# A change to a kernel

A Trainium2 kernel in raw Bass. Each change is traced through the code before it is run; then its result is given, and at the end why.

## The inputs

From the reference program:

~~~python
kernel_name = 'mk_flamingo_gated_d1_seqx_r4_9ecc74'
~~~

The reference program's inputs, by name, type and shape:

~~~text
x: float32 [16, 128, 512]
ctx_2048: float32 [16, 128, 512]
g_xattn: float32 [1]
g_ffn: float32 [1]
L0_xattn_Wq: float32 [128, 128]
L0_xattn_bq: float32 [128]
L0_xattn_Wk: float32 [128, 128]
L0_xattn_bk: float32 [128]
L0_xattn_Wv: float32 [128, 128]
L0_xattn_bv: float32 [128]
L0_xattn_Wo: float32 [128, 128]
L0_xattn_bo: float32 [128]
L0_ffn_gate_up_packed: int32 [2816, 64]
L0_ffn_gate_up_scales: float16 [4, 2816]
L0_ffn_down_packed: int32 [512, 176]
L0_ffn_down_scales: float16 [11, 512]
~~~

## The kernel

This version passes the check below. Parts that the changes do not touch are left out, as marked.

~~~python
from contextlib import ExitStack
import numpy as np
import concourse.bass as bass
from concourse import mybir
ALU = mybir.AluOpType
ACT = mybir.ActivationFunctionType
AXIS_X = mybir.AxisListType.X
F32 = mybir.dt.float32
F32R = mybir.dt.float32r
BF16 = mybir.dt.bfloat16
F16 = mybir.dt.float16
FP8E3 = mybir.dt.float8e3
U32 = mybir.dt.uint32
P = 128
B = 16
T = 512
HEADS = 8
KC = P // HEADS
ROT = KC // 2
KT = T // P
INNER = 1408
IT = INNER // P
GU = 2 * INNER // P
LN_EPS = 1e-5
RMS_EPS = 1e-6
SCORE_SCALE = KC ** -0.5
STACK = 64
PARTS = 3
MAX_ROWS = 2
OFF = -200.0
QUAD = 4
GROUP = 4
GU_WORDS, DN_WORDS = GU * T // 8, KT * INNER // 8
WORDS = GU_WORDS + DN_WORDS
PIECES = (slice(0, GU_WORDS // 2), slice(GU_WORDS // 2, GU_WORDS), slice(GU_WORDS, WORDS))
UNITS = 4
RING = 3
TILES = HEADS * KT
PER_SLOT = TILES // (UNITS * QUAD)
HALF_LOADS = 10
SPLIT_STORES = 2
def score_tiles(unit, slot):
    ahead, n = (2, 0) if unit == UNITS - 1 else (1, unit + 1)
    first = (n * QUAD + slot) * PER_SLOT
    return ahead, list(range(first, first + PER_SLOT))
def bank_before(at, n):
    return at - (RING if n >= RING else TILES - max(m for m in range(TILES) if m % RING == n) + n)
def turn_of(b, p):
    return b // 2 if isinstance(b, int) else (b - p) // 2
def attend(nc, d, keep):
    with ExitStack() as ctx:
        sb = lambda name, shape, dt: ctx.enter_context(nc.sbuf_tensor(name, shape, dt))
        ps = lambda name, shape, dt: ctx.enter_context(nc.psum_tensor(name, shape, dt))
        sem = lambda name: ctx.enter_context(nc.semaphore(name))
        two = range(2)
        halves = (slice(0, P // 2), slice(P // 2, P))
        wq, wk, wv = (sb(n, [P, P], F32) for n in ("wq", "wk", "wv"))
        bias = sb("qk_bias", [P, 2], F32)
# ... lines 59 to 74 left out
        v_ones = [sb(f"v_ones{p}", [P, KT, HEADS, 2 * KC], F32) for p in two]
        x_res = keep["x_res"]
        probs = [sb(f"probs{p}", [P, QUAD, 2, T], F32) for p in two]
        row_max = [sb(f"row_max{p}", [P, HEADS, KT], F32) for p in two]
        neg_max = [sb(f"neg_max{p}", [HEADS * KT, MAX_ROWS, P], F32R) for p in two]
        sums_of = sb("pv_sb", [P, T], F32)
        scale_of = sb("scale_of", [P, T], F32)
        heads_out = sb("heads_out", [P, T], F32)
        quad_out1 = sb("quad_out1", [P, T], F32)
        other_rows = sb("other_rows", [P, 2], F32)
        attn = sb("attn", [P, T], F32)
        wo = sb("wo", [P, P], F32)
        bias_o, gate_bias = sb("bias_o", [P, 1], F32), sb("gate_bias", [P, 1], F32)
        gate_in = sb("gate_in", [P, 2], F32)
        part_a, part_b = (sb(n, [P, WORDS], U32) for n in ("part_a", "part_b"))
        packed, sign = (probs[p][:].rearrange("p h k t -> p (h k t)").bitcast(U32)[:, 0:WORDS] for p in two)
        gu_sc16 = sb("gu_sc16", [KT * GU, P], F16)
        dn_sc16 = sb("dn_sc16", [IT * KT, P], F16)
        gu_sc32 = sb("gu_sc32", [KT * GU, P], F32)
        dn_sc32 = sb("dn_sc32", [IT * KT, P], F32)
        st_ps = [ps(f"st_ps{r}", [P, T], F32) for r in range(RING)]
        s_ps = [ps(f"s_ps{r}", [P, T], F32) for r in range(RING)]
        pv_ps = ps("pv_ps", [P, T], F32)
        first_banks = [(st_ps[0], st_ps[1]), (st_ps[2], s_ps[0]), (st_ps[0], st_ps[1])]
        misc_ps = ps("misc_ps", [P, T], F32)
        gates_in = sem("gates_in")
        weights_in = sem("weights_in")
        const_in = sem("const_in")
        packed_in = [sem(f"packed_in_{piece}") for piece in ("gate", "up", "down")]
        scales_in = sem("scales_in")
        bits = sem("bits")
        scales_f32 = sem("scales_f32")
        scales_t = sem("scales_t")
# ... lines 108 to 125 left out
        rotated = sem("rotated")
        heads = sem("heads1")
        rests = sem("rests1")
        stored = [sem(f"stored{p}") for p in two]
# ... lines 130 to 155 left out
        WEIGHTS, CONSTS, BLANKS = 16 * 3, 16 * 8, 4
        CONSTS_BIAS, CONSTS_ONES, CONSTS_ALL = 5, 7, 8
        half = IT // 2
        parts_of_values = [(vals, rows, part_of, piece, odd) for odd in two for vals, rows, part_of, piece in (
            (keep["gu_vals"], slice(0, half), IT, 0), (keep["gu_vals"], slice(half, IT), IT, 0),
            (keep["gu_vals"], slice(IT, IT + half), IT, 1), (keep["gu_vals"], slice(IT + half, GU), IT, 1),
            (keep["dn_vals"], slice(0, KT // 2), KT, 2), (keep["dn_vals"], slice(KT // 2, KT), KT, 2))]
        starting = lambda b, n: isinstance(b, int) and b < n
        with nc.Block() as block:
            def load_inputs(sp, b, p):
                sp.dma_start(xt[p][:], d["x"][bass.ds(b, 1)].rearrange("a p t -> (a p) t")).then_inc(loaded[p], 16)
                sp.dma_start(ct[p][:], d["ctx"][bass.ds(b, 1)].rearrange("a p t -> (a p) t")).then_inc(loaded[p], 16)
            def load_cv(sp, b):
                sp.dma_start(cv[:], d["ctx"][bass.ds(b, 1)].rearrange("a p t -> (a p) t")).then_inc(cv_in, 16)
            def store_split(sp, b, p):
                sp.wait_ge(rests, 2 * b + 2)
                for w in two:
                    rows = keep["qk_dram"][bass.ds(b, 1), :, :, w * ROT:(w + 1) * ROT].rearrange("a q h c s t -> (a q h) c (s t)")
                    sp.dma_start(rows, split[p][:, w].bitcast(F32).rearrange("p s t -> p (s t)")).then_inc(stored[p], 16)
            def load_half(sp, b, p, h):
                sp.wait_ge(stored[p], turn_of(b, p) * 16 * SPLIT_STORES + 16 * SPLIT_STORES)
                slots = slice(2 * h, 2 * h + 2)
                both = slice(0, 2 * KC)
                for stack, which, parts in ((q_stack, 0, ((0, 1, both), (2 * KC, 1, slice(0, 2 * KC, 2)))),
# ... lines 180 to 182 left out
                    for odd in two:
                        for row, step, take in parts:
# ... lines 185 to 187 left out
                            if which == 0:
                                rows = rows.rearrange("c (j two) t -> c j two t", two=2)[:, :, odd, :]
                            sp.dma_start(rows[:, slots, :], src[odd, take, slots, :]).then_inc(half_in[p][h], 16)
            def load_max(sp, b, p):
                sp.wait_ge(max_neg, b + 1)
                for r in range(MAX_ROWS):
                    row = P - MAX_ROWS + r
                    sp.dma_start(q_stack[p][row:row + 1, :, :].bitcast(F32).rearrange("a h t -> a (h t)"),
                                 neg_max[p][:, r, :].bitcast(F32)).then_inc(max_in[p], 16)
            def load_x(sp, b, p):
                sp.dma_start(x_res[p][:], d["x"][bass.ds(b, 1)].rearrange("a p t -> (a p) t")).then_inc(x_in[p], 16)
            def store_x(sp, b, p):
                sp.wait_ge(x_ok, b + 1)
                sp.dma_start(keep["x_dram"][bass.ds(b, 1)].rearrange("a p t -> (a p) t"), x_res[p][:]).then_inc(x_stored[p], 16)
            def sync_step(sp, b, p, left):
                if left and not starting(b, 1):
                    sp.wait_ge(st_done, b * TILES)
                    load_half(sp, b + 1, 1 - p, 1)
                if left:
                    sp.wait_ge(v_done, b + 1)
                    load_cv(sp, b + 1)
                if left >= 4:
                    sp.wait_ge(pass_done, b + 3)
                    load_inputs(sp, b + 4, p)
                if not starting(b, 2):
                    store_x(sp, b - 2, p)
                if left >= 2:
                    sp.wait_ge(st_done, b * TILES + TILES // 2)
                    load_half(sp, b + 2, p, 0)
                if left >= 3:
                    store_split(sp, b + 3, 1 - p)
                if not starting(b, 2):
                    sp.wait_ge(x_stored[p], turn_of(b, p) * 16)
                    load_x(sp, b, p)
                if left:
                    load_max(sp, b + 1, 1 - p)
            @block.sync
            def _(sp):
                load_inputs(sp, 0, 0)
                for n, name in enumerate(("g_xattn", "g_ffn")):
                    sp.dma_start(gate_in[:, n:n + 1], d[name].rearrange("(a n) -> a n", a=1).to_broadcast([P, 1])).then_inc(gates_in, 16)
                for out, name in ((wq, "wqT"), (wk, "wkT"), (bias, "qk_bias")):
                    sp.dma_start(out[:], d[name]).then_inc(weights_in, 16)
                load_inputs(sp, 1, 1)
                for out, name in ((cos, "cos"), (sin, "sin"), (wv, "wvT"), (keep["ident"], "ident"),
                                  (wo, "woT"), (other_rows, "other_rows")):
                    sp.dma_start(out[:], d[name]).then_inc(const_in, 16)
                sp.dma_start(bias_v[:], d["bv"].rearrange("(a n) -> a n", a=1).to_broadcast([P, P])).then_inc(const_in, 16)
                sp.dma_start(bias_o[:], d["bo"].rearrange("(p a) -> p a", a=1)).then_inc(const_in, 16)
                load_cv(sp, 0)
                for n in range(2):
                    rows = slice(n * INNER, (n + 1) * INNER)
                    sp.dma_start(packed[:, PIECES[n]].rearrange("p (t w) -> p t w", t=IT),
                                 d["gate_up_packed"][rows, :].rearrange("(t p) w -> p t w", p=P)).then_inc(packed_in[n], 16)
                sp.dma_start(packed[:, PIECES[2]].rearrange("p (t w) -> p t w", t=KT),
                             d["down_packed"].rearrange("(t p) w -> p t w", p=P)).then_inc(packed_in[2], 16)
                sp.dma_start(gu_sc16[:], d["gate_up_scales"].rearrange("g (t o) -> (g t) o", o=P)).then_inc(scales_in, 16)
                sp.dma_start(dn_sc16[:], d["down_scales"].rearrange("g (t o) -> (g t) o", o=P)).then_inc(scales_in, 16)
                for b in two:
                    sp.wait_ge(pass_done, b + 1)
                    load_inputs(sp, b + 2, b)
                sp.wait_ge(blank, BLANKS)
                store_split(sp, 0, 0)
                for h in two:
                    load_half(sp, 0, 0, h)
                store_split(sp, 1, 1)
                for h in two:
                    load_half(sp, 1, 1, h)
                store_split(sp, 2, 0)
                for b in two:
                    load_x(sp, b, b)
                load_max(sp, 0, 0)
                for b in two:
                    sync_step(sp, b, b, B - 1 - b)
                with sp.Fori(1, B // 2 - 2) as i:
                    for p in two:
                        sync_step(sp, i * 2 + p, p, 4)
                for b in range(B - 4, B):
                    sync_step(sp, b, b % 2, B - 1 - b)
                for b in (B - 2, B - 1):
                    store_x(sp, b, b % 2)
            def project_rot(pe, n, p, out):
                pe.wait_ge(normed, n + 1)
                pe.wait_ge(loaded[p], turn_of(n, p) * 32 + 32)
                for rows, w, x in ((halves[0], wq, xn), (halves[1], wk, ct)):
                    last = nc.tensor.matmul(out[rows], w[:, halves[0]], x[p][:], start=True, stop=True)
                last.then_inc(rot_done, 1)
            def project_pass(pe, n, p, out):
                for rows, w, x in ((halves[0], wq, xn), (halves[1], wk, ct)):
                    last = nc.tensor.matmul(out[rows], w[:, halves[1]], x[p][:], start=True, stop=True)
                last.then_inc(pass_done, 1)
            def project_v(pe, b):
                pe.wait_ge(cv_in, b * 16 + 16)
                for k in range(KT):
                    last = nc.tensor.matmul(misc_ps[:, k * P:(k + 1) * P], cv[:, k * P:(k + 1) * P], wv[:], start=True, stop=True)
                last.then_inc(v_done, 1)
            def score(pe, b, p, tiles):
                rows = slice(0, P - MAX_ROWS)
                for n in tiles:
                    head, qt = n // KT, n % KT
                    at = b * TILES + n
                    if n % (TILES // 2) == 0:
                        pe.wait_ge(half_in[p][n // (TILES // 2)], turn_of(b, p) * 16 * HALF_LOADS + 16 * HALF_LOADS)
                    if not (starting(b, 1) and n < RING):
                        pe.wait_ge(maxed, bank_before(at, n) + 1)
                    nc.tensor.matmul(s_ps[n % RING][:], q_stack[p][rows, head, qt * P:(qt + 1) * P],
                                     k_stack[p][rows, head // 2, :], start=True, stop=True).then_inc(scored, 1)
            def turn_max(pe, b, p):
                pe.wait_ge(maxed, b * TILES + TILES)
                pe.wait_ge(v_ready, b + 1)
                nc.tensor.transpose(misc_ps[0:HEADS * KT, 0:P], row_max[p][:].rearrange("p h k -> p (h k)"),
                                    keep["ident"][:]).then_inc(max_turned, 1)
            def values(pe, b, p, half, part):
                quad = half // 2
                at = b * UNITS + half
                kt = 2 * (half % 2) + part
                if part == 0:
                    pe.wait_ge(expd, (at + 1) * 2 * QUAD)
                    if half == 0:
                        pe.wait_ge(v_ready, b + 1)
# ... lines 308 to 314 left out
            def mix(pe, b):
                pe.wait_ge(quad_done, b * 2 + 2)
                nc.tensor.matmul(misc_ps[:], wo[:], heads_out[:], start=True, stop=True).then_inc(mixed, 1)
            def misc_free(pe, b):
                if starting(b, 2):
                    pe.wait_ge(max_neg, b + 1)
                else:
                    pe.wait_ge(attn_ok, b - 1)
            def tensor_step(pe, b, p, left):
                for unit in range(UNITS):
                    for slot in range(QUAD):
# ... lines 326 to 332 left out
                        for k in range(2):
                            n = 2 * (unit * QUAD + slot) + k
                            if not (starting(b, 1) and n < RING):
                                pe.wait_ge(expd, bank_before(b * TILES + n, n) + 1)
                            kt = 2 * (unit % 2) + k
                            nc.tensor.matmul(st_ps[n % RING][:], k_stack[p][:, head // 2, kt * P:(kt + 1) * P],
                                             q_stack[p][:, head, :], start=True, stop=True).then_inc(st_done, 1)
                        score(pe, b + ahead, (p + ahead) % 2, tiles[1:])
                        if unit == UNITS - 1 and slot == 0 and left:
                            turn_max(pe, b + 1, 1 - p)
                        if slot % 2 and unit:
                            values(pe, b, p, unit - 1, slot // 2)
                        elif slot % 2 and not starting(b, 1):
                            values(pe, b - 1, 1 - p, UNITS - 1, slot // 2)
                        if unit == 0 and slot == 1 and left >= 3:
                            misc_free(pe, b)
                            project_rot(pe, b + 3, 1 - p, misc_ps)
                        if unit == 1 and slot == 0 and left >= 3:
                            pe.wait_ge(biased, 2 * b + 7)
                            project_pass(pe, b + 3, 1 - p, misc_ps)
                        if unit == 2 and slot == 0 and left:
                            if left >= 3:
                                pe.wait_ge(heads, 2 * b + 7)
                            else:
                                misc_free(pe, b)
                            project_v(pe, b + 1)
                        if unit == 3 and slot == 2 and not starting(b, 1):
                            if left:
                                pe.wait_ge(max_neg, b + 2)
                            else:
                                misc_free(pe, b)
                            mix(pe, b - 1)
            @block.tensor
            def _(pe):
                pe.wait_ge(weights_in, WEIGHTS)
                for n in range(3):
                    if n == 2:
                        pe.wait_ge(const_in, CONSTS)
                        project_v(pe, 0)
                        pe.wait_ge(heads, 1)
                    project_rot(pe, n, n % 2, first_banks[n][0])
                    project_pass(pe, n, n % 2, first_banks[n][1])
                pe.wait_ge(scales_f32, 2)
                nc.tensor.transpose(pv_ps[:, 0:KT * GU], gu_sc32[:], keep["ident"][0:KT * GU, 0:KT * GU]).then_inc(scales_t, 1)
                nc.tensor.transpose(pv_ps[:, KT * GU:KT * GU + IT * KT], dn_sc32[:],
                                    keep["ident"][0:IT * KT, 0:IT * KT]).then_inc(scales_t, 1)
                pe.wait_ge(heads, 5)
                score(pe, 0, 0, range(TILES))
                turn_max(pe, 0, 0)
                score(pe, 1, 1, range(TILES // UNITS))
                pe.wait_ge(scales_ok, 2)
                for b in two:
                    tensor_step(pe, b, b, B - 1 - b)
                with pe.Fori(1, B // 2 - 2) as i:
                    for p in two:
                        tensor_step(pe, i * 2 + p, p, 4)
                for b in range(B - 4, B):
                    tensor_step(pe, b, b % 2, B - 1 - b)
                for part in range(2):
                    values(pe, B - 1, 1, UNITS - 1, part)
                pe.wait_ge(attn_ok, B - 1)
                mix(pe, B - 1)
            def inverse_dev(act, n, p):
                act.wait_ge(stat, n * 2 + 2)
                nc.scalar.activation(rstd[p][:, 0:1], moments[p][:, 1:2], ACT.Ln, bias=eps[:]).then_inc(var_log, 1)
                act.wait_ge(var_log, n + 1)
                nc.scalar.activation(rstd[p][:, 1:2], rstd[p][:, 0:1], ACT.Exp, scale=-0.5).then_inc(dev, 1)
            def bias_rot(act, n, p, rot_ps):
                act.wait_ge(rot_done, n + 1)
                nc.scalar.activation(proj[p][:, 0], rot_ps, ACT.Identity, bias=bias[:, 0:1], scale=scale[:]).then_inc(biased, 1)
            def bias_pass(act, n, p, pass_ps):
                act.wait_ge(pass_done, n + 1)
                if not starting(n, 2):
                    act.wait_ge(rests, n * 2 - 3)
                nc.scalar.activation(proj[p][:, 1], pass_ps, ACT.Identity, bias=bias[:, 1:2], scale=scale[:]).then_inc(biased, 1)
            def head_pass(act, n, p, pass_ps):
                if not starting(n, 2):
                    act.wait_ge(stored[p], turn_of(n, p) * 16 * SPLIT_STORES)
                nc.scalar.activation(split[p][:, 1, 0], pass_ps, ACT.Identity, bias=bias[:, 1:2], scale=scale[:]).then_inc(heads, 1)
            def head_rot(act, n, p):
                act.wait_ge(rotated, n + 1)
                nc.scalar.activation(split[p][:, 0, 0], swap[p][:], ACT.Copy).then_inc(heads, 1)
            def quad_out(act, b, quad):
                act.wait_ge(pv_done, b * UNITS + 2 * quad + 2)
                if not (starting(b, 1) and quad == 0):
                    act.wait_ge(quad_done, b * 2 + quad)
                nc.scalar.activation(sums_of[:], pv_ps[:], ACT.Copy).then_inc(pv_out, 1)
            def quad_inverse(act, b, quad):
                act.wait_ge(sums_up, b * 2 + quad + 1)
                nc.scalar.activation(scale_of[:], scale_of[:], ACT.Ln).then_inc(logs, 1)
                act.wait_ge(logs, b * 2 + quad + 1)
                nc.scalar.activation(scale_of[:], scale_of[:], ACT.Exp, bias=other_rows[:, quad:quad + 1], scale=-1.0).then_inc(inverses, 1)
            def gate(act, b):
                act.wait_ge(mixed, b + 1)
                if not starting(b, 1):
                    act.wait_ge(x_ok, b)
                nc.scalar.activation(attn[:], misc_ps[:], ACT.Identity, bias=gate_bias[:], scale=keep["gates"][:, 0:1]).then_inc(attn_ok, 1)
            def scalar_step(act, b, p, left):
                first = starting(b, 1)
                for unit in range(UNITS):
                    done = (b - 1, 1) if unit == 1 else (b, 0)
                    for slot in range(QUAD):
                        if slot == 0 and unit % 2 and not (first and unit == 1):
                            quad_out(act, *done)
                        for k in range(2):
                            n = 2 * (unit * QUAD + slot) + k
                            act.wait_ge(st_done, b * TILES + n + 1)
                            if slot == 0 and k == 0 and not (first and unit < 2):
                                act.wait_ge(pv_done, b * UNITS + unit - 1)
                            nc.scalar.activation(probs[unit % 2][:, slot, k], st_ps[n % RING][:], ACT.Exp).then_inc(expd, 1)
                        if left >= 3:
                            if unit == 0 and slot == 2:
                                bias_rot(act, b + 3, 1 - p, misc_ps[:])
                            if unit == 1 and slot == 1:
                                bias_pass(act, b + 3, 1 - p, misc_ps[:])
                            if unit == 1 and slot == 2:
                                head_pass(act, b + 3, 1 - p, misc_ps[:])
                            if unit == 2 and slot == 0:
                                head_rot(act, b + 3, 1 - p)
                        if left >= 4 and unit == 2 and slot == 1:
                            inverse_dev(act, b + 4, p)
                        if slot == (3 if unit == 1 else 2) and unit % 2 and not (first and unit == 1):
                            quad_inverse(act, *done)
                        if slot == 3 and unit == 3 and not first:
                            gate(act, b - 1)
            @block.scalar
            def _(act):
# ... lines 460 to 463 left out
                for n in range(3):
                    bias_rot(act, n, n % 2, first_banks[n][0][:])
                    bias_pass(act, n, n % 2, first_banks[n][1][:])
                    head_pass(act, n, n % 2, first_banks[n][1][:])
                    head_rot(act, n, n % 2)
                    if n < 2:
                        inverse_dev(act, n + 2, n)
                    if n == 1:
                        act.wait_ge(scales_in, 32)
                        nc.scalar.activation(gu_sc32[:], gu_sc16[:], ACT.Copy, scale=4.0).then_inc(scales_f32, 1)
                        nc.scalar.activation(dn_sc32[:], dn_sc16[:], ACT.Copy, scale=4.0).then_inc(scales_f32, 1)
                act.wait_ge(gates_in, 32)
                nc.scalar.activation(keep["gates"][:], gate_in[:], ACT.Tanh).then_inc(gated, 1)
                nc.scalar.preload_act_table_set("natural_log_exp_and_others")
                act.wait_ge(consts, CONSTS_ALL)
                act.wait_ge(bits, 6 * len(PIECES))
                for b in two:
                    scalar_step(act, b, b, B - 1 - b)
                with act.Fori(1, B // 2 - 2) as i:
                    for p in two:
                        scalar_step(act, i * 2 + p, p, 4)
                for b in range(B - 4, B):
                    scalar_step(act, b, b % 2, B - 1 - b)
                quad_out(act, B - 1, 1)
                quad_inverse(act, B - 1, 1)
                gate(act, B - 1)
            def quad_scale(engine, tensor_tensor, b, quad):
                engine.wait_ge(inverses, b * 2 + quad + 1)
                if quad == 0:
                    if not starting(b, 1):
                        engine.wait_ge(mixed, b)
                    tensor_tensor(heads_out[:], sums_of[:], scale_of[:], ALU.mult).then_inc(quad_done, 1)
                else:
                    tensor_tensor(quad_out1[:], sums_of[:], scale_of[:], ALU.mult).then_inc(quad_up, 1)
                    engine.wait_ge(quad_up, b + 1)
                    engine.wait_ge(quad_done, b * 2 + 1)
                    tensor_tensor(heads_out[:], heads_out[:], quad_out1[:], ALU.add).then_inc(quad_done, 1)
            def residual(engine, tensor_tensor, b, p):
                engine.wait_ge(x_in[p], turn_of(b, p) * 16 + 16)
                engine.wait_ge(attn_ok, b + 1)
                tensor_tensor(x_res[p][:], x_res[p][:], attn[:], ALU.add).then_inc(x_ok, 1)
            def statistics(dve, n, p):
                dve.wait_ge(loaded[p], turn_of(n, p) * 32 + 32)
                nc.vector.bn_stats(stats[p][:], xt[p][:]).then_inc(stat, 1)
                dve.wait_ge(stat, n * 2 + 1)
                dve.sem_inc(passed, 1)
                nc.vector.bn_aggr(moments[p][:], stats[p][:]).then_inc(stat, 1)
            def normalise(dve, n, p):
                dve.wait_ge(dev, n + 1)
                if not starting(n, 2):
                    dve.wait_ge(pass_done, n - 1)
                nc.vector.tensor_scalar(xn[p][:], xt[p][:], moments[p][:, 0:1], rstd[p][:, 1:2], ALU.subtract,
                                        ALU.mult).then_inc(normed, 1)
            def find_partners(dve, n, p):
                dve.wait_ge(biased, n * 2 + 1)
                if not starting(n, 2):
                    dve.wait_ge(rests, n * 2 - 2)
                dve.sem_inc(passed, 1)
                nc.vector.stream_shuffle(swap[p][:], proj[p][:, 0], partner).then_inc(swapped, 1)
            def take_v(dve, b, p):
                dve.wait_ge(v_done, b + 1)
                if not starting(b, 2):
                    dve.wait_ge(pv_done, b * UNITS - UNITS)
                for q in two:
                    quad = slice(q * QUAD, (q + 1) * QUAD)
                    last = nc.vector.tensor_tensor(
                        v_ones[p][:, :, quad, v_cols[q]], misc_ps[:].rearrange("p (k h c) -> p k h c", k=KT, c=KC)[:, :, quad, :],
                        bias_v[:].rearrange("p (h c) -> p h c", c=KC)[:, quad, :].unsqueeze(1).to_broadcast([P, KT, QUAD, KC]),
                        ALU.add)
                last.then_inc(v_ready, 1)
            def maxima(dve, b, p, tiles):
                for n in tiles:
                    head, qt = n // KT, n % KT
                    dve.wait_ge(scored, b * TILES + n + 1)
                    if n == 0 and not starting(b, 2):
                        dve.wait_ge(max_turned, b - 1)
                    nc.vector.tensor_reduce(row_max[p][:, head, qt:qt + 1], s_ps[n % RING][:], AXIS_X,
                                            ALU.max).then_inc(maxed, 1)
            def negate(dve, b, p):
                dve.wait_ge(max_turned, b + 1)
                if not starting(b, 2):
                    dve.wait_ge(max_in[p], turn_of(b, p) * 16 * MAX_ROWS)
                head, rest = neg_max[p][:, 0, :], neg_max[p][:, 1, :]
                nc.vector.tensor_scalar(head, misc_ps[0:HEADS * KT, 0:P], -1.0, None, ALU.mult).then_inc(max_head, 1)
                dve.wait_ge(max_head, b + 1)
                nc.vector.scalar_tensor_tensor(rest, misc_ps[0:HEADS * KT, 0:P], -1.0, head.bitcast(F32), ALU.mult,
                                               ALU.subtract).then_inc(max_neg, 1)
            def quad_sums(dve, b, quad):
                dve.wait_ge(pv_out, b * 2 + quad + 1)
                dve.sem_inc(passed, 1)
                nc.vector.stream_shuffle(scale_of[:], sums_of[:], spread[quad]).then_inc(sums_up, 1)
            def take_apart(dve, n):
                w = PIECES[n]
                dve.wait_ge(packed_in[n], 16)
                nc.vector.tensor_scalar(part_a[:, w], packed[:, w], 0x07070707, 3, ALU.bitwise_and,
                                        ALU.logical_shift_left).then_inc(bits, 1)
                nc.vector.tensor_scalar(sign[:, w], packed[:, w], 0x08080808, 4, ALU.bitwise_and,
                                        ALU.logical_shift_left).then_inc(bits, 1)
                nc.vector.tensor_scalar(part_b[:, w], packed[:, w], 0x70707070, 1, ALU.bitwise_and,
                                        ALU.logical_shift_right).then_inc(bits, 1)
                dve.wait_ge(bits, 6 * n + 3)
                nc.vector.tensor_tensor(part_a[:, w], part_a[:, w], sign[:, w], ALU.bitwise_or).then_inc(bits, 1)
                nc.vector.tensor_scalar(packed[:, w], packed[:, w], 0x80808080, None, ALU.bitwise_and).then_inc(bits, 1)
                dve.wait_ge(bits, 6 * n + 5)
                nc.vector.tensor_tensor(part_b[:, w], part_b[:, w], packed[:, w], ALU.bitwise_or).then_inc(bits, 1)
            def nibble_values(dve, n):
                vals, rows, part_of, piece, odd = parts_of_values[n]
                by = (part_a, part_b)[odd][:, PIECES[piece]].bitcast(FP8E3).rearrange("p (t c) -> p t c", t=part_of)
                first = rows.start - (IT if piece == 1 else 0)
                nc.vector.tensor_copy(vals[:, rows, odd, :], by[:, first:first + rows.stop - rows.start, :]).then_inc(vals_ok, 1)
            def vector_step(dve, b, p, left):
                for unit in range(UNITS):
                    done = (b - 1, 1) if unit == 1 else (b, 0)
                    for slot in range(QUAD):
                        ahead, tiles = score_tiles(unit, slot)
                        if ahead <= left:
                            maxima(dve, b + ahead, (p + ahead) % 2, tiles)
                        if not left and unit * QUAD + slot < len(parts_of_values):
                            nibble_values(dve, unit * QUAD + slot)
                        if unit == 0 and slot == 3 and left >= 3:
                            find_partners(dve, b + 3, 1 - p)
                        if unit % 2 and slot == 0 and not (starting(b, 1) and unit == 1):
                            quad_sums(dve, *done)
                        if unit == 1 and slot == 3 and left >= 4:
                            statistics(dve, b + 4, p)
                        if unit == 2 and slot == 1 and left:
                            take_v(dve, b + 1, 1 - p)
                        if unit == 3 and slot == 0 and left:
                            negate(dve, b + 1, 1 - p)
                        if unit == 3 and slot == 2 and left >= 4:
                            normalise(dve, b + 4, p)
            @block.vector
            def _(dve):
                nc.vector.memset(eps[:], LN_EPS).then_inc(consts, 1)
# ... lines 598 to 601 left out
                dve.wait_ge(consts, 3)
                for column in two:
                    nc.vector.tensor_scalar(bias[:, column:column + 1], bias[:, column:column + 1], scale[:], None,
                                            ALU.mult).then_inc(consts, 1)
                normalise(dve, 0, 0)
                statistics(dve, 1, 1)
                for p in two:
                    nc.vector.memset(v_ones[p][:], 1.0).then_inc(consts, 1)
                normalise(dve, 1, 1)
                for n in range(3):
                    find_partners(dve, n, n % 2)
                    dve.wait_ge(const_in, CONSTS)
                    dve.wait_ge(swapped, n + 1)
                    nc.vector.tensor_tensor(swap[n % 2][:], swap[n % 2][:], sin[:], ALU.mult).then_inc(sine, 1)
                    if n == 0:
                        take_apart(dve, n)
                        dve.wait_ge(const_in, CONSTS)
                        dve.wait_ge(consts, CONSTS_ONES)
                        take_v(dve, 0, 0)
                    if n < 2:
                        statistics(dve, n + 2, n)
                        normalise(dve, n + 2, n)
                    if n:
                        take_apart(dve, n)
                dve.wait_ge(scales_t, 2)
                nc.vector.tensor_copy(keep["gu_sc"][:].rearrange("p g t -> p (g t)"), pv_ps[:, 0:KT * GU]).then_inc(scales_ok, 1)
                nc.vector.tensor_copy(keep["dn_sc"][:].rearrange("p g t -> p (g t)"), pv_ps[:, KT * GU:KT * GU + IT * KT]).then_inc(scales_ok, 1)
                maxima(dve, 0, 0, range(TILES))
                negate(dve, 0, 0)
                dve.wait_ge(gated, 1)
                nc.vector.tensor_tensor(gate_bias[:], bias_o[:], keep["gates"][:, 0:1], ALU.mult).then_inc(consts, 1)
                maxima(dve, 1, 1, range(TILES // UNITS))
                for b in two:
                    vector_step(dve, b, b, B - 1 - b)
                with dve.Fori(1, B // 2 - 2) as i:
                    for p in two:
                        vector_step(dve, i * 2 + p, p, 4)
                for b in range(B - 4, B):
                    vector_step(dve, b, b % 2, B - 1 - b)
                quad_sums(dve, B - 1, 1)
                quad_scale(dve, nc.vector.tensor_tensor, B - 1, 1)
                residual(dve, nc.vector.tensor_tensor, B - 1, 1)
            def rotate(pool, n, p):
                pool.wait_ge(swapped, n + 1)
                nc.gpsimd.tensor_tensor(proj[p][:, 0], proj[p][:, 0], cos[:], ALU.mult).then_inc(cosine, 1)
                if not starting(n, 3):
                    nc.gpsimd.tensor_tensor(swap[p][:], swap[p][:], sin[:], ALU.mult).then_inc(sine, 1)
                pool.wait_ge(cosine, n + 1)
                pool.wait_ge(sine, n + 1)
                nc.gpsimd.tensor_tensor(swap[p][:], swap[p][:], proj[p][:, 0], ALU.add).then_inc(rotated, 1)
            def rest_pass(pool, n, p):
                pool.wait_ge(heads, n * 2 + 1)
                nc.gpsimd.tensor_tensor(split[p][:, 1, 1], proj[p][:, 1], split[p][:, 1, 0].bitcast(F32),
                                        ALU.subtract).then_inc(rests, 1)
            def rest_rot(pool, n, p):
                pool.wait_ge(heads, n * 2 + 2)
                nc.gpsimd.tensor_tensor(split[p][:, 0, 1], swap[p][:], split[p][:, 0, 0].bitcast(F32),
                                        ALU.subtract).then_inc(rests, 1)
            def pool_step(pool, b, p, left):
                if not starting(b, 2):
                    residual(pool, nc.gpsimd.tensor_tensor, b - 2, p)
                if left >= 3:
                    rotate(pool, b + 3, 1 - p)
                    rest_pass(pool, b + 3, 1 - p)
                if not starting(b, 1):
                    quad_scale(pool, nc.gpsimd.tensor_tensor, b - 1, 1)
                if left >= 3:
                    rest_rot(pool, b + 3, 1 - p)
                quad_scale(pool, nc.gpsimd.tensor_tensor, b, 0)
            @block.gpsimd
            def _(pool):
                for tile in q_stack:
                    nc.gpsimd.memset(tile[:].bitcast(F32), 0.0).then_inc(blank, 1)
                for tile in k_stack:
                    nc.gpsimd.memset(tile[:].bitcast(F32), 1.0).then_inc(blank, 1)
                pool.wait_ge(const_in, CONSTS)
                for n in range(3):
                    rotate(pool, n, n % 2)
# ... lines 680 to 689 left out
AHEAD = 4
TILES_W = GU + KT * -(-IT // KT)
def feed_forward(nc, d, keep):
    with ExitStack() as ctx:
        sb = lambda name, shape, dt: ctx.enter_context(nc.sbuf_tensor(name, shape, dt))
        ps = lambda name, shape, dt: ctx.enter_context(nc.psum_tensor(name, shape, dt))
        sem = lambda name: ctx.enter_context(nc.semaphore(name))
        two = range(2)
        groups = B // GROUP
        ORDER = [k for bank in ((IT - 2) % 2, (IT - 1) % 2) for k in (2 * bank, 2 * bank + 1)]
# ... lines 700 to 724 left out
        heads = sem("heads3")
# ... lines 726 to 739 left out
        gu_vals, dn_vals, gu_sc, dn_sc = (keep[n] for n in ("gu_vals", "dn_vals", "gu_sc", "dn_sc"))
# ... lines 741 to 747 left out
        LOOPED = GU // AHEAD
        STATS, LN, TURN, BEHIND = (LOOPED - 1) * AHEAD, LOOPED * AHEAD, GU, GU + 6
        def source(t):
            if isinstance(t, int) and t >= GU:
                row, g0, n = chunks[t - GU]
                return n, [dn_vals[:, row, o, g0 * 64:(g0 + n) * 64] for o in range(2)], dn_sc[:, g0:g0 + n, row]
            return (KT, [gu_vals[:, bass.ds(t, 1), o, :].rearrange("p a c -> p (a c)") for o in range(2)],
                    gu_sc[:, :, bass.ds(t, 1)].rearrange("p g a -> p (g a)"))
        def place(kind, t):
            if isinstance(t, int) and t >= GU:
                row, g0, n = chunks[t - GU]
                return keep["dn_" + kind][:, g0:g0 + n, row * P:(row + 1) * P]
            return keep["gu_" + kind][:, :, bass.ds(t * P, P)]
        def scale_tile(tensor_tensor, t, p):
            n, vals, scales = source(t)
            for odd in range(2):
                out = wtile[p][:, 0:n * P].rearrange("p (g c two) -> p g c two", g=n, two=2)[:, :, :, odd]
                last = tensor_tensor(out, vals[odd].rearrange("p (g c) -> p g c", g=n),
                                     scales.unsqueeze(2).to_broadcast([P, n, P // 2]), ALU.mult)
            last.then_inc(w_scaled[0 if p == 0 else 1], 1)
        with nc.Block() as block:
            @block.sync
            def _(sp):
                def load(g, p):
                    sp.dma_start(xg[p][:], keep["x_dram"][bass.ds(g * GROUP, GROUP)].rearrange("j p t -> p j t")).then_inc(xg_in[p], 16)
                def store(g):
                    for j in range(GROUP):
                        sp.wait_ge(y_ok, g * GROUP + j + 1)
                        sp.dma_start(d["out"][bass.ds(g * GROUP + j, 1)].rearrange("a p t -> (a p) t"), y_out[:, j]).then_inc(stored, 16)
# ... lines 777 to 789 left out
            def weight_rest(dve, t, p):
                dve.wait_ge(w_heads, t + 1)
                nc.vector.tensor_tensor(place("rest", t), wt_ps[p][:, 0:source(t)[0], :], place("head", t).bitcast(F32),
                                        ALU.subtract).then_inc(w_rests, 1)
                if p == 0 and not (isinstance(t, int) and t + AHEAD >= TILES_W):
                    scale_tile(nc.vector.tensor_tensor, t + AHEAD, p)
            def statistics(dve, g, i, p):
                dve.wait_ge(xg_in[p], i * 16 + 16)
                for j in range(GROUP):
                    nc.vector.bn_stats(stats[:, j, :], xg[p][:, j, :]).then_inc(stat, 1)
                for j in range(GROUP):
                    dve.wait_ge(stat, g * 8 + j + 1)
                    nc.vector.bn_aggr(moments[:, j, :], stats[:, j, :]).then_inc(stat, 1)
            def normalise(dve, g, p):
                dve.wait_ge(dev, g + 1)
                nc.vector.reciprocal(rstd[:, 1, :], rstd[:, 0, :]).then_inc(inv, 1)
                dve.wait_ge(inv, g + 1)
                for j in range(GROUP):
                    nc.vector.tensor_scalar(xn[:, j, :], xg[p][:, j, :], moments[:, j, 0:1], rstd[:, 1, j:j + 1],
                                            ALU.subtract, ALU.mult).then_inc(normed, 1)
            def input_rests(dve, g, part):
                for n in (2 * part, 2 * part + 1):
                    k = ORDER[n]
                    dve.wait_ge(heads, g * 8 + 2 * n + 2)
                    nc.vector.tensor_tensor(x_rest[:, k], gu_ps[k // 2][:, k % 2], x_head[:, k].bitcast(F32),
                                            ALU.subtract).then_inc(rests, 1)
# ... lines 816 to 868 left out
            def weight_head(act, t, p):
                act.wait_ge(w_turned, t + 1)
                nc.scalar.activation(place("head", t), wt_ps[p][:, 0:source(t)[0], :], ACT.Copy).then_inc(w_heads, 1)
            @block.gpsimd
            def _(pool):
                def step(t, p):
                    if not (isinstance(t, int) and t < AHEAD):
                        pool.wait_ge(w_turned, t - AHEAD + 1)
                    scale_tile(nc.gpsimd.tensor_tensor, t, p)
# ... lines 878 to 885 left out
            def deviations(act, g):
                act.wait_ge(stat, g * 8 + 8)
                nc.scalar.activation(rstd[:, 0, :], moments[:, :, 1], ACT.Sqrt, bias=eps[:, 0:1]).then_inc(dev, 1)
            def input_heads(act, g, part):
                for n in (2 * part, 2 * part + 1):
                    k = ORDER[n]
                    act.wait_ge(turned, g * KT + n + 1)
                    nc.scalar.activation(x_head[:, k], gu_ps[k // 2][:, k % 2], ACT.Copy).then_inc(heads, 1)
                    nc.scalar.activation(x_bf16[:, k], gu_ps[k // 2][:, k % 2], ACT.Copy).then_inc(heads, 1)
            def scalar_group(act, g, last):
                for t in range(IT):
# ... lines 897 to 938 left out
            def turn_weight(pe, t, p):
                rounds = t // AHEAD if isinstance(t, int) else (t - p) // AHEAD
                pe.wait_ge(w_scaled[0 if p == 0 else 1], rounds + 1 if p == 0 else rounds * (AHEAD - 1) + p)
                if not (isinstance(t, int) and t < AHEAD):
                    pe.wait_ge(w_rests, t - AHEAD + 1)
                for k in range(source(t)[0]):
                    last = nc.tensor.transpose(wt_ps[p][:, k, :], wtile[p][:, k * P:(k + 1) * P], keep["ident"][:])
                last.then_inc(w_turned, 1)
            def gate_up(pe, g, t):
                at = g * IT + t
                if t == 0:
                    pe.wait_ge(heads, g * 8 + 8)
                    pe.wait_ge(rests, g * 4 + 4)
                elif t > 1:
# ... lines 953 to 962 left out
            def project_down(pe, g, t, first):
# ... lines 964 to 976 left out
                last.then_inc(down, 1)
            def turn_inputs(pe, g, part):
                if part == 0:
                    pe.wait_ge(normed, g * GROUP + GROUP)
                for k in ORDER[2 * part:2 * part + 2]:
                    for j in range(GROUP):
                        last = nc.tensor.transpose(gu_ps[k // 2][:, k % 2, j * P:(j + 1) * P], xn[:, j, k * P:(k + 1) * P],
                                                   keep["ident"][:])
                    last.then_inc(turned, 1)
# ... lines 986 to 1019 left out
def build(nc, d):
    with ExitStack() as ctx:
        sb = lambda name, shape, dt: ctx.enter_context(nc.sbuf_tensor(name, shape, dt))
        keep = {
            "ident": sb("ident", [P, P], F32),
            "gu_vals": sb("gu_vals", [P, GU, 2, T // 2], BF16),
# ... lines 1026 to 1029 left out
            "x_stored": [ctx.enter_context(nc.semaphore(f"x_stored{p}")) for p in range(2)],
            "gates": sb("gates", [P, 2], F32),
            "qk_dram": nc.dram_tensor("qk_scratch", [B, 2, HEADS, KC, 2, T], F32).ap(),
            "x_dram": nc.dram_tensor("x_scratch", [B, P, T], F32).ap(),
# ... lines 1034 to 1042 left out
def kernel(**inputs):
# ... lines 1044 to 1054 left out
    arrays = {
# ... lines 1056 to 1061 left out
        "cos": np.tile(cos, (2 * HEADS, 1)).astype(np.float32), "sin": np.tile(sin, (2 * HEADS, 1)).astype(np.float32),
# ... lines 1063 to 1065 left out
    d = {name: nc.dram_tensor(name + "_dram", v.shape, mybir.dt.from_np(v.dtype), kind="ExternalInput").ap()
         for name, v in arrays.items()}
    d["out"] = nc.dram_tensor("out_dram", (B, P, T), F32, kind="ExternalOutput").ap()
# ... lines 1069 to 1072 left out
~~~

## The check

Each version is built for the chip and then run in the instruction-level simulator with its race detector on. The run must end, and the outputs must be finite and agree with the reference within bounds. A version can fail by a data race, a semaphore race, a deadlock, NaN or inf, wrong values, a read of memory that it has not written, or a refusal by the build. The simulator fills memory that was never written with NaN and refuses most reads of bytes that still belong to an earlier tile.

## Change 1, to the kernel above

~~~diff
--- before.py
+++ after.py
@@ -32,6 +32,7 @@
 GROUP = 4
 GU_WORDS, DN_WORDS = GU * T // 8, KT * INNER // 8
 WORDS = GU_WORDS + DN_WORDS
+BIT_STEPS = 6
 PIECES = (slice(0, GU_WORDS // 2), slice(GU_WORDS // 2, GU_WORDS), slice(GU_WORDS, WORDS))
 UNITS = 4
 RING = 3
@@ -87,7 +88,8 @@
         bias_o, gate_bias = sb("bias_o", [P, 1], F32), sb("gate_bias", [P, 1], F32)
         gate_in = sb("gate_in", [P, 2], F32)
         part_a, part_b = (sb(n, [P, WORDS], U32) for n in ("part_a", "part_b"))
-        packed, sign = (probs[p][:].rearrange("p h k t -> p (h k t)").bitcast(U32)[:, 0:WORDS] for p in two)
+        room = keep["gu_vals"][:].rearrange("p t o c -> p (t o c)").bitcast(U32)
+        packed, sign = (room[:, p * WORDS:(p + 1) * WORDS] for p in two)
         gu_sc16 = sb("gu_sc16", [KT * GU, P], F16)
         dn_sc16 = sb("dn_sc16", [IT * KT, P], F16)
         gu_sc32 = sb("gu_sc32", [KT * GU, P], F32)
@@ -235,14 +237,6 @@
                 sp.dma_start(bias_v[:], d["bv"].rearrange("(a n) -> a n", a=1).to_broadcast([P, P])).then_inc(const_in, 16)
                 sp.dma_start(bias_o[:], d["bo"].rearrange("(p a) -> p a", a=1)).then_inc(const_in, 16)
                 load_cv(sp, 0)
-                for n in range(2):
-                    rows = slice(n * INNER, (n + 1) * INNER)
-                    sp.dma_start(packed[:, PIECES[n]].rearrange("p (t w) -> p t w", t=IT),
-                                 d["gate_up_packed"][rows, :].rearrange("(t p) w -> p t w", p=P)).then_inc(packed_in[n], 16)
-                sp.dma_start(packed[:, PIECES[2]].rearrange("p (t w) -> p t w", t=KT),
-                             d["down_packed"].rearrange("(t p) w -> p t w", p=P)).then_inc(packed_in[2], 16)
-                sp.dma_start(gu_sc16[:], d["gate_up_scales"].rearrange("g (t o) -> (g t) o", o=P)).then_inc(scales_in, 16)
-                sp.dma_start(dn_sc16[:], d["down_scales"].rearrange("g (t o) -> (g t) o", o=P)).then_inc(scales_in, 16)
                 for b in two:
                     sp.wait_ge(pass_done, b + 1)
                     load_inputs(sp, b + 2, b)
@@ -257,6 +251,14 @@
                 for b in two:
                     load_x(sp, b, b)
                 load_max(sp, 0, 0)
+                for n in range(2):
+                    rows = slice(n * INNER, (n + 1) * INNER)
+                    sp.dma_start(packed[:, PIECES[n]].rearrange("p (t w) -> p t w", t=IT),
+                                 d["gate_up_packed"][rows, :].rearrange("(t p) w -> p t w", p=P)).then_inc(packed_in[n], 16)
+                sp.dma_start(packed[:, PIECES[2]].rearrange("p (t w) -> p t w", t=KT),
+                             d["down_packed"].rearrange("(t p) w -> p t w", p=P)).then_inc(packed_in[2], 16)
+                sp.dma_start(gu_sc16[:], d["gate_up_scales"].rearrange("g (t o) -> (g t) o", o=P)).then_inc(scales_in, 16)
+                sp.dma_start(dn_sc16[:], d["down_scales"].rearrange("g (t o) -> (g t) o", o=P)).then_inc(scales_in, 16)
                 for b in two:
                     sync_step(sp, b, b, B - 1 - b)
                 with sp.Fori(1, B // 2 - 2) as i:
@@ -372,12 +374,12 @@
                         pe.wait_ge(heads, 1)
                     project_rot(pe, n, n % 2, first_banks[n][0])
                     project_pass(pe, n, n % 2, first_banks[n][1])
+                pe.wait_ge(heads, 5)
+                score(pe, 0, 0, range(TILES))
                 pe.wait_ge(scales_f32, 2)
                 nc.tensor.transpose(pv_ps[:, 0:KT * GU], gu_sc32[:], keep["ident"][0:KT * GU, 0:KT * GU]).then_inc(scales_t, 1)
                 nc.tensor.transpose(pv_ps[:, KT * GU:KT * GU + IT * KT], dn_sc32[:],
                                     keep["ident"][0:IT * KT, 0:IT * KT]).then_inc(scales_t, 1)
-                pe.wait_ge(heads, 5)
-                score(pe, 0, 0, range(TILES))
                 turn_max(pe, 0, 0)
                 score(pe, 1, 1, range(TILES // UNITS))
                 pe.wait_ge(scales_ok, 2)
@@ -476,7 +478,6 @@
                 nc.scalar.activation(keep["gates"][:], gate_in[:], ACT.Tanh).then_inc(gated, 1)
                 nc.scalar.preload_act_table_set("natural_log_exp_and_others")
                 act.wait_ge(consts, CONSTS_ALL)
-                act.wait_ge(bits, 6 * len(PIECES))
                 for b in two:
                     scalar_step(act, b, b, B - 1 - b)
                 with act.Fori(1, B // 2 - 2) as i:
@@ -552,20 +553,26 @@
                 dve.wait_ge(pv_out, b * 2 + quad + 1)
                 dve.sem_inc(passed, 1)
                 nc.vector.stream_shuffle(scale_of[:], sums_of[:], spread[quad]).then_inc(sums_up, 1)
-            def take_apart(dve, n):
+            def take_apart(dve, n, part):
                 w = PIECES[n]
-                dve.wait_ge(packed_in[n], 16)
-                nc.vector.tensor_scalar(part_a[:, w], packed[:, w], 0x07070707, 3, ALU.bitwise_and,
-                                        ALU.logical_shift_left).then_inc(bits, 1)
-                nc.vector.tensor_scalar(sign[:, w], packed[:, w], 0x08080808, 4, ALU.bitwise_and,
-                                        ALU.logical_shift_left).then_inc(bits, 1)
-                nc.vector.tensor_scalar(part_b[:, w], packed[:, w], 0x70707070, 1, ALU.bitwise_and,
-                                        ALU.logical_shift_right).then_inc(bits, 1)
-                dve.wait_ge(bits, 6 * n + 3)
-                nc.vector.tensor_tensor(part_a[:, w], part_a[:, w], sign[:, w], ALU.bitwise_or).then_inc(bits, 1)
-                nc.vector.tensor_scalar(packed[:, w], packed[:, w], 0x80808080, None, ALU.bitwise_and).then_inc(bits, 1)
-                dve.wait_ge(bits, 6 * n + 5)
-                nc.vector.tensor_tensor(part_b[:, w], part_b[:, w], packed[:, w], ALU.bitwise_or).then_inc(bits, 1)
+                if part == 0:
+                    dve.wait_ge(packed_in[n], 16)
+                    nc.vector.tensor_scalar(part_a[:, w], packed[:, w], 0x07070707, 3, ALU.bitwise_and,
+                                            ALU.logical_shift_left).then_inc(bits, 1)
+                elif part == 1:
+                    nc.vector.tensor_scalar(sign[:, w], packed[:, w], 0x08080808, 4, ALU.bitwise_and,
+                                            ALU.logical_shift_left).then_inc(bits, 1)
+                elif part == 2:
+                    nc.vector.tensor_scalar(part_b[:, w], packed[:, w], 0x70707070, 1, ALU.bitwise_and,
+                                            ALU.logical_shift_right).then_inc(bits, 1)
+                elif part == 3:
+                    dve.wait_ge(bits, BIT_STEPS * n + 3)
+                    nc.vector.tensor_tensor(part_a[:, w], part_a[:, w], sign[:, w], ALU.bitwise_or).then_inc(bits, 1)
+                elif part == 4:
+                    nc.vector.tensor_scalar(packed[:, w], packed[:, w], 0x80808080, None, ALU.bitwise_and).then_inc(bits, 1)
+                else:
+                    dve.wait_ge(bits, BIT_STEPS * n + 5)
+                    nc.vector.tensor_tensor(part_b[:, w], part_b[:, w], packed[:, w], ALU.bitwise_or).then_inc(bits, 1)
             def nibble_values(dve, n):
                 vals, rows, part_of, piece, odd = parts_of_values[n]
                 by = (part_a, part_b)[odd][:, PIECES[piece]].bitcast(FP8E3).rearrange("p (t c) -> p t c", t=part_of)
@@ -578,8 +585,13 @@
                         ahead, tiles = score_tiles(unit, slot)
                         if ahead <= left:
                             maxima(dve, b + ahead, (p + ahead) % 2, tiles)
-                        if not left and unit * QUAD + slot < len(parts_of_values):
-                            nibble_values(dve, unit * QUAD + slot)
+                        nth = unit * QUAD + slot
+                        if 1 <= left <= len(PIECES) and nth % 2 and nth // 2 < BIT_STEPS:
+                            take_apart(dve, len(PIECES) - left, nth // 2)
+                        if not left and nth == 0:
+                            dve.wait_ge(bits, BIT_STEPS * len(PIECES))
+                        if not left and nth < len(parts_of_values):
+                            nibble_values(dve, nth)
                         if unit == 0 and slot == 3 and left >= 3:
                             find_partners(dve, b + 3, 1 - p)
                         if unit % 2 and slot == 0 and not (starting(b, 1) and unit == 1):
@@ -614,20 +626,16 @@
                     dve.wait_ge(swapped, n + 1)
                     nc.vector.tensor_tensor(swap[n % 2][:], swap[n % 2][:], sin[:], ALU.mult).then_inc(sine, 1)
                     if n == 0:
-                        take_apart(dve, n)
-                        dve.wait_ge(const_in, CONSTS)
                         dve.wait_ge(consts, CONSTS_ONES)
                         take_v(dve, 0, 0)
                     if n < 2:
                         statistics(dve, n + 2, n)
                         normalise(dve, n + 2, n)
-                    if n:
-                        take_apart(dve, n)
+                maxima(dve, 0, 0, range(TILES))
+                negate(dve, 0, 0)
                 dve.wait_ge(scales_t, 2)
                 nc.vector.tensor_copy(keep["gu_sc"][:].rearrange("p g t -> p (g t)"), pv_ps[:, 0:KT * GU]).then_inc(scales_ok, 1)
                 nc.vector.tensor_copy(keep["dn_sc"][:].rearrange("p g t -> p (g t)"), pv_ps[:, KT * GU:KT * GU + IT * KT]).then_inc(scales_ok, 1)
-                maxima(dve, 0, 0, range(TILES))
-                negate(dve, 0, 0)
                 dve.wait_ge(gated, 1)
                 nc.vector.tensor_tensor(gate_bias[:], bias_o[:], keep["gates"][:, 0:1], ALU.mult).then_inc(consts, 1)
                 maxima(dve, 1, 1, range(TILES // UNITS))
~~~

### Trace

1. The diff, in order.
 - Constant `BIT_STEPS = 6`.
 - `packed` and `sign` move from `probs[0]`/`probs[1]` to `keep["gu_vals"]` viewed as U32.
 - SP block: five loads (three packed pieces on `packed_in`, `gu_sc16` and `dn_sc16` on `scales_in`) leave the place after `load_cv(sp, 0)` and go after `load_max(sp, 0, 0)`.
 - PE: `pe.wait_ge(heads, 5)` and `score(pe, 0, 0, ...)` now precede the `scales_f32` wait and the two transposes into `pv_ps`.
 - ACT: `act.wait_ge(bits, 6 * len(PIECES))` is removed.
 - DVE: `take_apart` is split into six parts, run in `vector_step` for `left` 3, 2, 1, with a `bits` wait before `nibble_values` at `left` 0.
 - DVE prologue: the `take_apart` calls and one repeated `const_in` wait go; `maxima(0)` and `negate(0)` move before the `scales_t` wait.

2. The new room. `gu_vals` is `[P, 22, 2, 256]` BF16, so 11264 elements, 22528 bytes or 5632 U32 words per partition. `WORDS` is 1408 + 704 = 2112. `packed` takes words 0..2111 and `sign` 2112..4223, both inside 5632 and disjoint. U32 alignment is met at these word offsets. No allocation grows. Closed.

3. Do the `nibble_values` writes, which land on the room, overtake readers of `packed` or `sign`? The last reader is part 5 of n = 2, at `left` 1. At b = 15, nth 0, `dve.wait_ge(bits, BIT_STEPS * len(PIECES))` asks for 18, and there are exactly 3 × 6 increments. `nibble_values` itself reads `part_a` and `part_b`, complete at 18. That line closes it.

4. The parts inside `take_apart`. `left` is 3, 2, 1 for b = 12, 13, 14, giving n = 0, 1, 2. nth 1, 3, 5, 7, 9, 11 give part 0 to 5. For n = 1, part 3 waits for 9: 6 from n = 0 plus parts 0 to 2. That also makes the in-place write of `packed` in part 4 follow its three readers. Part 5 waits for 11, after parts 3 and 4. The Trainium skill says a DVE read after a write on the same engine needs a semaphore; these waits supply it. The steady loop passes `left` 4, so no step runs there. The bitwise operators are unchanged, and the counts hold.

5. The removed ACT wait on `bits`. It guarded the first `Exp` into `probs`, then shared with `packed` and `sign`. After the move `probs` holds no packed words. Had it stayed, ACT would wait for 18 before the steps in which DVE makes them, so its removal agrees with the rest.

6. The moved PE block. `score(0)` writes `s_ps` and waits on `maxed`; `maxima(0)` now comes earlier on DVE too, ahead of its `scales_t` wait. The pair therefore matches: DVE does not wait for the transposes before reducing. `negate(0)`, however, waits for `max_turned` 1, and PE issues `turn_max(0)` only after `pe.wait_ge(scales_f32, 2)`. The question is who raises `scales_f32`, and when.

7. `scales_f32` is raised on ACT in the prologue, in lines the diff leaves alone: `if n == 1: act.wait_ge(scales_in, 32)` followed by the two copies from `gu_sc16` and `dn_sc16`. `scales_in` reaches 32 from the two scale loads, 16 each. Those are now behind `load_max(sp, 0, 0)` on SP. That function begins with `sp.wait_ge(max_neg, b + 1)`, that is `max_neg` ≥ 1, from `negate(0)`.

8. Following that chain: the scale loads need `max_neg` 1; `max_neg` needs `max_turned` 1; `max_turned` needs PE past `scales_f32` 2; `scales_f32` needs ACT past `scales_in` 32; `scales_in` needs the scale loads. This is a cycle, with no other printed increment of `scales_in`.

9. Does the run stop even earlier on the same ACT wait? ACT before it has done n = 0 and n = 1: `head_pass` and `head_rot` each raise `heads`, so `heads` is 4. The n = 2 calls stand after the wait in program order. PE asks for `heads` ≥ 5 before `score(0)`, so it blocks there already. SP reaches `store_split(sp, 2, 0)`, which waits for `rests` ≥ 2·2 + 2 = 6. `rests` 5 and 6 come from `rest_pass` and `rest_rot` for n = 2, which wait for `heads` ≥ 5 and ≥ 6. So SP stops before `load_x` and `load_max`, hence before the scale loads. The tighter cycle is SP on `rests` 6, Pool on `heads` 5, ACT on `scales_in` 32, SP.

10. Could ACT be stopped before its wait, or could something release it? `inverse_dev(act, 3, 1)` needs `stat` 8. DVE supplies it through `statistics(3)` in its n = 1 trip, once SP has loaded x for turn 3 after `pass_done` 2. PE supplies `pass_done` 2 from its own n = 0 and 1 projections. `head_rot(1)` needs `rotated` 2 from Pool, which needs the const loads, unaffected. So ACT does arrive at `scales_in`. The omitted ACT lines stand before the loop, and the omitted Pool lines cannot make ACT pass a wait on `scales_in`. In the old order SP issued both scale loads before its `pass_done` waits, outside any of this.

11. DVE at that moment: its n = 2 trip starts with `find_partners(2)`, needing `biased` 5 from ACT's `bias_rot(2)`, which also stands after the blocked wait. So DVE halts too, and PE, ACT, SP, Pool and DVE all end waiting.

12. Other faults before that point? Nothing has written `gu_vals` by then: the packed loads are not issued and `take_apart` belongs to b = 12 onward. The early projections, `take_v(0)` and x loads keep their waits; the dropped second `const_in` wait in the n = 0 trip repeats the one a few lines above it. No race or unwritten read is met earlier.

13. Weighing: the room, the parts and the `bits` counts close. The load move does not: ACT's `scales_in` wait sits in the prologue before the n = 2 projection, while SP can issue those loads only after work that depends on n = 2. It is certain on every schedule, since each wait is program-ordered on its engine. The forecast is a hang in the prologue.

Verdict before the run: it deadlocks (chance of passing: 2 in 100).

### Result

The version deadlocked.

~~~text
DeadlockException: Deadlock detected!
simulate(): machine quiescent with 9 timeline(s) still parked — deadlock:
  Core 0: DVE waits for ACT, ACT waits for SP, SP waits for PL, PL waits for DVE.
  The program has branches, so an instruction said to be still to come may never run.
  Core 0: DVE is stuck at I-3493 (EventSemaphore, just before kernel.py:523): biased (Sem127) is 4 and must be >= 5. ACT I-2466 (Activation, kernel.py:404) would add 1, but comes 2 instructions after I-2463, where ACT is stuck; 11 more instructions would add to it.
  Core 0: ACT is stuck at I-2463 (Activation, kernel.py:475): scales_in (Sem108) is 0 and must be >= 32. SP I-138 (DMACopy, kernel.py:260) would add 16, but comes 9 instructions after I-128, where SP is stuck; 1 more instruction would add to it.
  Core 0: SP is stuck at I-128 (DMACopy, kernel.py:176): rests1 (Sem133) is 4 and must be >= 6. PL I-4478 (TensorTensor, kernel.py:662) would add 1, but comes 3 instructions after I-4473, where PL is stuck; 11 more instructions would add to it.
  Core 0: PL is stuck at I-4473 (TensorTensor, kernel.py:654): swapped (Sem128) is 2 and must be >= 3. DVE I-3494 (StreamShuffle, kernel.py:523) would add 1, but comes 1 instruction after I-3493, where DVE is stuck; 5 more instructions would add to it.
  Core 0: PE is stuck at I-596 (EventSemaphore, just before kern
~~~

## Trying a fix

Step 9 found this cycle: ACT I-2463 has scales_in 0 of 32, SP I-128 has rests1 4 of 6, PL I-4473 stops at swapped 2 of 3 ahead of heads, and DVE I-3493 has biased 4 of 5. The scale loads must precede SP's dependent waits.

~~~diff
--- before.py
+++ after.py
@@ -238,4 +238,6 @@
                 sp.dma_start(bias_o[:], d["bo"].rearrange("(p a) -> p a", a=1)).then_inc(const_in, 16)
                 load_cv(sp, 0)
+                sp.dma_start(gu_sc16[:], d["gate_up_scales"].rearrange("g (t o) -> (g t) o", o=P)).then_inc(scales_in, 16)
+                sp.dma_start(dn_sc16[:], d["down_scales"].rearrange("g (t o) -> (g t) o", o=P)).then_inc(scales_in, 16)
                 for b in two:
                     sp.wait_ge(pass_done, b + 1)
@@ -258,6 +260,4 @@
                 sp.dma_start(packed[:, PIECES[2]].rearrange("p (t w) -> p t w", t=KT),
                              d["down_packed"].rearrange("(t p) w -> p t w", p=P)).then_inc(packed_in[2], 16)
-                sp.dma_start(gu_sc16[:], d["gate_up_scales"].rearrange("g (t o) -> (g t) o", o=P)).then_inc(scales_in, 16)
-                sp.dma_start(dn_sc16[:], d["down_scales"].rearrange("g (t o) -> (g t) o", o=P)).then_inc(scales_in, 16)
                 for b in two:
                     sync_step(sp, b, b, B - 1 - b)
~~~

Both scale loads now precede every SP wait, so scales_in reaches 32 and ACT goes on to n = 2. Their buffers are separate, and no count or space total changes. The late packed loads are first needed at b = 12. PE and DVE then agree on score, turn_max, negate and the scale copies. The remaining risk is an ordering in left-out lines or a race in the reused gu_vals room; it looks small. Chance of passing: 90 in 100.

The patched version passed the check.

The pass confirms that both scale loads, issued ahead of SP's waits, break the cycle; nothing was run on a chip. The patch cures the fault and gives up the late place of these two loads only. By the printed waits, directly before `store_split(sp, 2, 0)` would also do (not run). "Step 9 found this cycle" is too wide: step 9 leaves DVE out, and step 11 has its stop on `biased`.

## Why change 1 failed

By the code, a cycle forms when each engine's wait stands in program order before its work that would release another's wait. Before the change SP issued both scale loads ahead of its first wait, the one on `pass_done`, which kept ACT's wait safe. The Trainium skill's page on debugging hangs lists unsatisfiable semaphore waits as a cause, so a chip would hang too (not run).

The trace in hindsight. The forecast of a hang was right. Steps 7 and 9 decided it: the scale loads sit behind SP waits that depend on ACT work standing after its `scales_in` wait.

Step 9 is false in one link: "The tighter cycle is SP on `rests` 6, Pool on `heads` 5, ACT on `scales_in` 32, SP." Pool stops earlier, in `rotate` for n = 2, at `pool.wait_ge(swapped, n + 1)`, and waits there for DVE, so DVE belongs to the cycle.

The cycle through `max_neg` in step 8 also stands in the code, but SP stops before `load_max`; the patched version breaks it as well. The pass also agrees with steps 2 to 5, whose room, counts and removed wait it keeps.

To carry over. When DMA loads move later on an issuing queue, find each engine's wait on their semaphore, and check that no wait now ahead of the loads depends on work which that engine does after its own wait.
